# A change to a kernel

A Trainium2 kernel in raw Bass. Each change is traced through the code before it is run; then its result is given, and at the end why.

## The inputs

From the reference program:

~~~python
kernel_name = 'mk_xattn_seq_d4_seqx_r4_a7ee6d'
~~~

The reference program's inputs, by name, type and shape:

~~~text
x: float32 [16, 100, 256]
ctx_1024: float32 [16, 361, 256]
mask_BxS2_bf1: bool [16, 361]
L0_xattn_wq: float32 [256, 256]
L0_xattn_bq: float32 [256]
L0_xattn_wk: float32 [256, 256]
L0_xattn_bk: float32 [256]
L0_xattn_wv: float32 [256, 256]
L0_xattn_bv: float32 [256]
L0_xattn_wo: float32 [256, 256]
L0_xattn_bo: float32 [256]
L0_xattn_ln1_g: float32 [256]
L0_xattn_ln1_b: float32 [256]
L0_xattn_ln2_g: float32 [256]
L0_xattn_ln2_b: float32 [256]
L0_xattn_w1: float32 [256, 1024]
L0_xattn_b1: float32 [1024]
L0_xattn_w2: float32 [1024, 256]
L0_xattn_b2: float32 [256]
L1_xattn_wq: float32 [256, 1024]
L1_xattn_wk: float32 [256, 1024]
L1_xattn_wv: float32 [256, 1024]
L1_xattn_wo: float32 [1024, 256]
L1_xattn_norm_w: float32 [256]
L2_xattn_Wq: float32 [256, 1024]
L2_xattn_Wk: float32 [256, 1024]
L2_xattn_Wv: float32 [256, 1024]
L2_xattn_Wo: float32 [1024, 256]
L2_xattn_ln_gamma: float32 [256]
L2_xattn_ln_beta: float32 [256]
L3_xattn_Wq: float32 [256, 256]
L3_xattn_bq: float32 [256]
L3_xattn_Wk: float32 [256, 256]
L3_xattn_bk: float32 [256]
L3_xattn_Wv: float32 [256, 256]
L3_xattn_bv: float32 [256]
L3_xattn_Wo: float32 [256, 256]
L3_xattn_bo: float32 [256]
L3_xattn_gq: float32 [256]
L3_xattn_betaq: float32 [256]
L3_xattn_gkv: float32 [256]
L3_xattn_betakv: float32 [256]
~~~

## The kernel

This version passes the check below. Parts that the changes do not touch are left out, as marked.

~~~python
import concourse.bass as bass
from concourse import mybir
from contextlib import ExitStack
fp32 = mybir.dt.float32
f32r = mybir.dt.float32r
u8 = mybir.dt.uint8
ALU = mybir.AluOpType
ACT = mybir.ActivationFunctionType
AX = mybir.AxisListType
B, SQ, SK, E, H = 16, 100, 361, 256, 16
KE = E // 128
KV_TILES = -(-SK // 128)
KV_ROWS = [min(128, SK - 128 * t) for t in range(KV_TILES)]
SKP = 128 * KV_TILES
SKE = SK + SK % 2
# ... lines 16 to 31 left out
def build(nc, a, consts, out):
    stack = ExitStack()
    with stack:
# ... lines 35 to 38 left out
        def sem(name):
            return stack.enter_context(nc.semaphore(name))
        X = sb("X", [SQ, B, E])
# ... lines 42 to 45 left out
        ROWS = sb("ROWS", [SQ, 5, E])
        W_RAW = sb("W_RAW", [128, 3, 2048])
        WO = sb("WO", [128, 2048])
        C = sb("C", [128, 2, KV_TILES, E])
# ... lines 50 to 61 left out
        strips_dram = nc.dram_tensor("strips", (2, 4, 32, 4, SKE), fp32, kind="Internal").ap()
# ... lines 63 to 74 left out
        w_in = {n: [sem(f"{n}_w{c}_in") for c in range(3)] for n in names}
        wo_in = {n: sem(f"{n}_wo_in") for n in names}
        def raw(c, n):
            return W_RAW[:, c, 0:KE * n].rearrange("p (k n) -> p k n", k=KE)
        def load_weights(eng, n):
            if n == "ffn":
                eng.dma_start(raw(0, FF), a["L0_xattn_w1"].rearrange("(k p) n -> p k n", p=128)).then_inc(w_in[n][0], 16)
# ... lines 82 to 84 left out
            for c, which in enumerate("kvq"):
                eng.dma_start(raw(c, width), a[up + which].rearrange("(k p) n -> p k n", p=128)).then_inc(w_in[n][c], 16)
        def load_output_weights(eng, n):
            if n == "ffn":
                src = a["L0_xattn_w2"]
            elif n in ("L1", "L2"):
                src = a["L1_xattn_wo" if n == "L1" else "L2_xattn_Wo"]
            else:
                eng.dma_start(WO[:, 0:KE * E].rearrange("p (k n) -> p k n", k=KE),
                              a[n + ("_xattn_wo" if n == "L0" else "_xattn_Wo")].rearrange("(k p) n -> p k n", p=128)).then_inc(wo_in[n], 16)
                return
            eng.dma_start(WO[:, :].rearrange("p (t n) -> p t n", t=8),
                          src.rearrange("(t p) n -> p t n", p=128)).then_inc(wo_in[n], 16)
        def load_context(eng, n, slot, s_in):
# ... lines 99 to 122 stand in the diff
                eng.memset(MV[:, :, :], 1.0)
        PASSED[:] = [sem("passed")]
        S = {k: sem("ffn_" + k) for k in
             ("high_w", "low_w", "product", "taken", "rounded", "split", "summed", "added", "stats", "moments", "powers", "rstd", "normed")}
        s_out = sem("out_written")
        NZ = {k: sem("narrow_" + k) for k in
             ("made", "scored", "maxed", "exped", "turned", "unloaded_even", "unloaded_odd",
              "k_high", "k_low", "q_high", "q_low", "x_high", "x_low", "c_high", "c_low", "v_taken", "po_taken", "inverse", "scaled",
              "o_taken", "added", "x_stats", "x_moments", "x_power", "x_rstd", "x_normed", "out_biased",
              "c_stats", "c_moments", "c_power", "c_rstd", "c_normed",
              "gain", "doubled_even", "doubled_odd", "w_high", "w_low", "biased", "bias_scaled", "bias_spread", "bo_made", "ones", "padded")}
        strips_out = [sem(f"narrow_strips{n}_out") for n in range(2)]
        strips_in = [sem(f"narrow_strips{n}_in") for n in range(2)]
        kept_out = [sem(f"narrow_kept{n}_out") for n in range(2)]
        kept_in = [sem(f"narrow_kept{n}_in") for n in range(2)]
        narrow_sems = (NZ, strips_out, strips_in, kept_out, kept_in)
        def clear_narrow(sp):
            for z in [*NZ.values(), *strips_out, *strips_in, *kept_out, *kept_in]:
                sp.sem_clear(z)
        def narrow_layer(nm):
            first = nm == "L0"
            NSLOT = 4
            WK, WV, WQ = 0, 512, 1024
            QUADS = 6
            Z, strips_out, strips_in, kept_out, kept_in = narrow_sems
            here = ExitStack()
            def local(name, shape, dt=fp32):
                return here.enter_context(nc.sbuf_tensor(f"{nm}_{name}", shape, dt))
            WH, WL = local("WH", [128, 2048], f32r), local("WL", [128, 2048], f32r)
            RAWD = local("RAWD", [128, KE, 512])
            CTH2, CTL2 = local("CTH", [128, 2, KE, SKE], f32r), local("CTL", [128, 2, KE, SKE], f32r)
            KS = local("KS", [128, 2, 2, 2, SKE], f32r)
            KA = local("KA", [128, 2, NSLOT, SKE], f32r)
# ... lines 156 to 158 left out
            XN = local("XN", [SQ, 2, E])
            XTH, XTL = local("XTH", [128, KE, 2 * SQ], f32r), local("XTL", [128, KE, 2 * SQ], f32r)
            P = local("P", [SQ, 8, SKP])
# ... lines 162 to 167 left out
                return PT[:, g % QUADS, :]
            def w(W, at, width, k, n0, n1):
                return W[:, at + width * k + n0:at + width * k + n1]
            def jobs_at(s, q):
# ... lines 172 to 210 stand in the diff
                kind, s, n = key
                return {"K": lambda: (Z["k_low"], 2 * s + n + 1), "V": lambda: (Z["v_taken"], 2 * s + n + 1),
                        "C": lambda: (Z["c_low"], KE * s + n + 1), "X": lambda: (Z["x_low"], s // 2 + 1),
                        "Q": lambda: (Z["q_low"], 2 * s + n + 1), "P": lambda: (Z["po_taken"], s + 1),
                        "N": lambda: (Z["scaled"], s + 1), "M": lambda: (Z["o_taken"], s + 1), "O": lambda: (Z["added"], s + 1),
                        "B": lambda: (Z["bo_made"], 1), "W": lambda: (Z["biased"], 1)}[kind]()
            def bank(key):
                return PJ[job_no[key] % 2]
# ... lines 219 to 236 stand in the diff
                            sp.dma_start(kept_dram[s, part], half[:, s % 2, :, 0:SK].bitcast(fp32)).then_inc(kept_out[s % 2], 16)
                    def fetch(s):
                        for part, half in enumerate((CTH2, CTL2)):
                            sp.dma_start(half[:, s % 2, :, 0:SK].bitcast(fp32), kept_dram[s, part]).then_inc(kept_in[s % 2], 16)
# ... lines 241 to 255 stand in the diff
                        sp.wait_ge(Z["w_low"], 3)
# ... lines 257 to 278 stand in the diff
                def _(pe):
                    def begin(key):
                        n = job_no[key]
                        if n >= 2:
                            pe.wait_ge(*taken(order[n - 2]))
                        return PJ[n % 2]
                    def product3(dst, pairs):
                        todo = [x for lh, ll, rh, rl in pairs for x in ((lh, rh), (lh, rl), (ll, rh))]
                        for n, (l, r) in enumerate(todo):
                            last = nc.tensor.matmul(dst, l, r, start=n == 0, stop=n == len(todo) - 1)
                        last.then_inc(Z["made"], 1)
                    def context_ready(s):
                        if first:
                            pe.wait_ge(Z["c_low"], KE * (s + 1))
                        else:
                            pe.wait_ge(kept_in[s % 2], 32 * (s // 2 + 1))
# ... lines 295 to 301 stand in the diff
                        for n in range(8):
                            c, t = (n // 2, n % 2) if n < 4 else (2, n - 4)
                            b = nm + ("cb" if c < 2 else "xb")
                            for k in range(KE):
                                l = raw(c, E)[:, k, 128 * t:128 * t + 128] if c < 2 else RAWD[:, k, 128 * t:128 * t + 128]
                                last = nc.tensor.matmul(dst[:, n:n + 1], l, col(b, k), start=k == 0, stop=k == KE - 1)
                        last.then_inc(Z["made"], 1)
                    def context_turn(key):
                        _, s, k = key
                        pe.wait_ge(Z["c_normed"], s + 1)
                        dst = begin(key)
                        for t, r in enumerate(KV_ROWS):
                            last = nc.tensor.transpose(dst[:, 128 * t:128 * t + r], CN[0:r, s % 2, t, 128 * k:128 * k + 128], ident[0:r, 0:r])
                        last.then_inc(Z["made"], 1)
                    def keys(key):
# ... lines 317 to 321 left out
                    def values(key):
                        _, s, n = key
                        context_ready(s)
                        pe.wait_ge(Z["w_low"], 2)
                        dst = begin(key)
                        for t in ((0, 1) if n == 0 else (2,)):
                            r = KV_ROWS[t]
                            todo = [x for k in range(KE) for lh, ll in [[c[:, s % 2, k, 128 * t:128 * t + r] for c in (CTH2, CTL2)]]
                                    for rh, rl in [[w(W, WV, E, k, 0, E) for W in (WH, WL)]] for x in ((lh, rh), (lh, rl), (ll, rh))]
                            at = E * (t % 2)
                            for m, (x, y) in enumerate(todo):
                                last = nc.tensor.matmul(dst[0:r, at:at + E], x, y, start=m == 0, stop=m == len(todo) - 1)
                        last.then_inc(Z["made"], 1)
                    def query_turn(key):
                        s = key[1]
                        pe.wait_ge(Z["x_normed"], s // 2 + 1)
                        dst = begin(key)
                        for k in range(KE):
                            for v in range(2):
                                last = nc.tensor.transpose(dst[:, 2 * SQ * k + SQ * v:2 * SQ * k + SQ * v + SQ], XN[:, v, 128 * k:128 * k + 128],
                                                           ident[0:SQ, 0:SQ])
                        last.then_inc(Z["made"], 1)
                    def queries(key):
                        _, s, t = key
                        pe.wait_ge(Z["x_low"], s // 2 + 1)
# ... lines 347 to 366 stand in the diff
                        dst = begin(key)
                        for q in range(NSLOT):
                            last = nc.tensor.transpose(dst[0:SQ, 128 * q:128 * q + 128], PC[:, SQ * q:SQ * q + SQ], ident)
                        last.then_inc(Z["made"], 1)
                    def output_turn(key):
                        s = key[1]
                        pe.wait_ge(Z["scaled"], s + 1)
                        dst = begin(key)
                        for k in range(KE):
                            last = nc.tensor.transpose(dst[:, SQ * k:SQ * k + SQ], ON[:, 128 * k:128 * k + 128], ident[0:SQ, 0:SQ])
                        last.then_inc(Z["made"], 1)
                    def project(key):
                        s = key[1]
                        pe.wait_ge(Z["o_taken"], s + 1)
                        dst = begin(key)
                        for k in range(KE):
                            last = nc.tensor.matmul(dst[0:SQ, 0:E], OT[:, k, :], WO[:, E * k:E * k + E], start=k == 0, stop=k == KE - 1)
                        last.then_inc(Z["made"], 1)
                    def output_bias(key):
                        pe.wait_ge(Z["bias_spread"], 1)
                        pe.wait_ge(wo_in[nm], 16)
                        dst = begin(key)
                        for k in range(KE):
# ... lines 390 to 400 stand in the diff
                        v = SQ * (s % 2)
                        for Q_, rows in ((QA, 32), (QB, 16)):
                            for j in range(4):
                                r = slice(32 * j, 32 * j + rows)
                                last = nc.tensor.matmul(PSB[0:SQ, j, 0:SKE], Q_[r, s // 2 % 2, q, v:v + SQ], KA[r, s % 2, q, :],
                                                        start=rows == 32, stop=rows == 16)
                        last.then_inc(Z["scored"], 1)
                    def turn(g, i):
                        pe.wait_ge(Z["exped"], 4 * g + 2 * i + 2)
                        if i:
                            pe.wait_ge(Z["unloaded_even"], g + 1)
                        elif g:
                            pe.wait_ge(Z["unloaded_odd"], g)
                        for n in range(2):
                            for t in range(KV_TILES):
                                last = nc.tensor.transpose(PPB[:, n, SQ * t:SQ * t + SQ], P[:, (4 * g + 2 * i + n) % 8, 128 * t:128 * t + 128],
# ... lines 417 to 422 stand in the diff
                        a_, b_ = jobs_at(s, q)
                        g = NSLOT * s + q
                        if 1 <= g <= NSLOT * B:
                            turn(g - 1, 0)
# ... lines 427 to 435 left out
                def _(act):
                    def split_high(c):
                        gain = nm + "cg"
                        act.wait_ge(w_in[nm][c], 16)
                        if first and c == 0:
                            act.wait_ge(s_vec, 16)
# ... lines 442 to 446 left out
                        for k in range(KE):
                            src = RAWD[:, k, :] if c == 2 else raw(c, E)[:, k, :]
                            last = nc.scalar.activation(w(WH, at, n, k, 0, n), src, ACT.Identity, bias=0.0, scale=GQ[:, k:k + 1] if c == 2 else col(gain, k))
                        last.then_inc(Z["w_high"], 1)
                    def double(k):
                        act.wait_ge(w_in[nm][2], 16)
# ... lines 453 to 455 left out
                    def evict(key, dst, src, done, **kw):
                        act.wait_ge(Z["made"], job_no[key] + 1)
                        nc.scalar.activation(dst, src, ACT.Identity if "bias" in kw else ACT.Copy, **kw).then_inc(Z[done], 1)
                    def keys(key):
                        _, s, t = key
# ... lines 461 to 467 stand in the diff
                        if n == 0:
                            evict(key, VN[:, s % 2, 0:2, :, 0:16], bank(key)[:, 0:2 * E].rearrange("p (t h d) -> p t h d", t=2, h=H), "v_taken")
                        else:
                            evict(key, VN[0:KV_ROWS[2], s % 2, 2, :, 0:16], bank(key)[0:KV_ROWS[2], 0:E].rearrange("p (h d) -> p h d", h=H), "v_taken")
                    def context(key):
                        _, s, k = key
                        if s >= 2:
                            act.wait_ge(kept_out[s % 2], 32 * (s // 2))
                        evict(key, CTH2[:, s % 2, k, 0:SK], bank(key)[:, 0:SK], "c_high")
                    def queries(key):
                        _, s, t = key
                        evict(key, QA[:, s // 2 % 2, t, :], bank(key)[:, 0:2 * SQ], "q_high", bias=BIAS[:, 4 + t:5 + t], scale=1.0)
                    def job(key):
                        kind, s, n = key
                        if kind == "K":
                            keys(key)
                        elif kind == "V":
                            values(key)
                        elif kind == "C":
                            context(key)
                        elif kind == "X":
                            evict(key, XTH[:, :, :].rearrange("p k n -> p (k n)"), bank(key)[:, 0:4 * SQ], "x_high")
                        elif kind == "Q":
                            queries(key)
                        elif kind == "P":
                            evict(key, PC[:, :], bank(key)[:, 0:4 * SQ], "po_taken")
                        elif kind == "M":
                            evict(key, OT[:, 0:KE, :].rearrange("p k n -> p (k n)"), bank(key)[:, 0:KE * SQ], "o_taken")
# ... lines 496 to 502 left out
                    def unload(g):
                        act.wait_ge(Z["turned"], 2 * g + 1)
                        if g >= QUADS:
                            act.wait_ge(Z["made"], job_no["P", (g - QUADS) // NSLOT, 0] + 1)
                        nc.scalar.activation(pt(g)[:, 0:2 * KV_TILES * SQ].rearrange("p (n c) -> p n c", n=2), PPB[:, :, 0:KV_TILES * SQ],
# ... lines 508 to 521 stand in the diff
                        turns = 1 <= g <= NSLOT * B
                        if turns:
                            unload(g - 1)
                        if s < B:
                            exponential(g, 0)
# ... lines 527 to 535 left out
                def _(dve):
                    def split_low(c):
                        dve.wait_ge(Z["w_high"], c + 1)
                        at, n = ((WK, E), (WV, E), (WQ, 512))[c]
                        for k in range(KE):
                            src = RAWD[:, k, :] if c == 2 else raw(c, E)[:, k, :]
# ... lines 542 to 544 left out
                    def double(k):
                        dve.wait_ge(w_in[nm][2], 16)
# ... lines 547 to 549 left out
                    def biases(key):
                        dve.wait_ge(Z["made"], job_no[key] + 1)
                        at = VEC_COLS[nm + "bk"]
                        nc.vector.tensor_tensor(BIAS[:, :], bank(key)[:, 0:8], VEC[:, at:at + 8], ALU.add).then_inc(Z["biased"], 1)
# ... lines 554 to 557 left out
                    def plain_low(key, lo, hi, src, high, n, low):
                        dve.wait_ge(Z[high], n)
                        nc.vector.tensor_tensor(lo, src, hi.bitcast(fp32), ALU.subtract).then_inc(Z[low], 1)
                    def biased_low(key, lo, hi, src, bias, high, n, low):
                        dve.wait_ge(Z[high], n)
                        nc.vector.scalar_tensor_tensor(out=lo, in0=src, scalar=bias, in1=hi.bitcast(fp32), op0=ALU.add, op1=ALU.subtract).then_inc(Z[low], 1)
                    def normal(key):
                        s = key[1]
                        src = bank(key)[0:SQ, 0:512].rearrange("p (h r) -> p h r", h=H)
                        dve.wait_ge(Z["made"], job_no[key] + 1)
                        nc.vector.reciprocal(RDEN[:, :], src[:, :, 16]).then_inc(Z["inverse"], 1)
                        dve.wait_ge(Z["inverse"], s + 1)
                        if s:
                            dve.wait_ge(Z["made"], job_no["M", s - 1, 0] + 1)
                        nc.vector.tensor_tensor(ON[:, :].rearrange("p (h d) -> p h d", h=H), src[:, :, 0:16], RDEN[:, :].unsqueeze(2).to_broadcast([SQ, H, 16]),
                                                ALU.mult).then_inc(Z["scaled"], 1)
                    def finish(key):
                        s = key[1]
                        x = X[:, s, :]
                        dve.wait_ge(Z["made"], job_no[key] + 1)
                        dve.wait_ge(Z["out_biased"], s + 1)
                        nc.vector.tensor_tensor(x, bank(key)[0:SQ, 0:E], x, ALU.add).then_inc(Z["added"], 1)
                    def job(key):
# ... lines 581 to 587 stand in the diff
                                       2 * s + n + 1, "q_low")
                        elif kind == "C":
                            if s >= 2:
                                dve.wait_ge(kept_out[s % 2], 32 * (s // 2))
                            plain_low(key, CTL2[:, s % 2, n, 0:SK], CTH2[:, s % 2, n, 0:SK], bank(key)[:, 0:SK], "c_high", KE * s + n + 1, "c_low")
                        elif kind == "X":
# ... lines 594 to 599 left out
                        elif kind == "B":
                            dve.wait_ge(Z["made"], job_no[key] + 1)
                            if first:
                                dve.wait_ge(s_rows, 16 * len(row_src))
                            nc.vector.tensor_tensor(BO[:, :], bank(key)[0:SQ, 0:E], ROWS[:, 0 if first else 4, :], ALU.add).then_inc(Z["bo_made"], 1)
                        elif kind == "W":
                            biases(key)
                    def maximum(g, i):
                        s, q = divmod(g, NSLOT)
                        dve.wait_ge(Z["scored"], g + 1)
                        nc.vector.tensor_reduce(MX[:, s % 2, 4 * q + 2 * i:4 * q + 2 * i + 2], PSB[0:SQ, 2 * i:2 * i + 2, 0:SK], AX.X, ALU.max,
                                                negate=True).then_inc(Z["maxed"], 1)
                    def unload(g):
                        dve.wait_ge(Z["turned"], 2 * g + 2)
                        if g >= QUADS:
                            dve.wait_ge(Z["made"], job_no["P", (g - QUADS) // NSLOT, 0] + 1)
                        nc.vector.tensor_copy(pt(g)[:, 2 * KV_TILES * SQ:4 * KV_TILES * SQ].rearrange("p (n c) -> p n c", n=2),
                                              PPB[:, :, 0:KV_TILES * SQ]).then_inc(Z["unloaded_odd"], 1)
                    def context_stats(s, t):
                        if t == 0:
                            dve.wait_ge(s_c[s % 2], 32 * (s // 2 + 1))
# ... lines 621 to 623 left out
                    def context_moments(s):
                        dve.wait_ge(Z["c_stats"], s + 1)
                        if s:
                            dve.wait_ge(Z["c_normed"], s)
                        for t, r in enumerate(KV_ROWS):
# ... lines 629 to 634 stand in the diff
                    def x_moments(u):
                        dve.wait_ge(Z["x_stats"], u // 2 + 1)
                        for v in range(2):
                            last = nc.vector.bn_aggr(MV[0:SQ, 4 + v, :], BN[0:SQ, 4 + v, :])
                        last.then_inc(Z["x_moments"], 1)
                    def x_norm(u):
                        dve.wait_ge(Z["x_rstd"], u // 2 + 1)
                        if u:
                            dve.wait_ge(Z["made"], job_no["X", u - 2, 0] + 1)
                        for v in range(2):
                            last = nc.vector.tensor_scalar(XN[:, v, :], X[:, u + v, :], MV[0:SQ, 4 + v, 0:1], RS[0:SQ, 4 + v:5 + v], ALU.subtract, ALU.mult)
                        last.then_inc(Z["x_normed"], 1)
                    if first:
                        for t in range(KV_TILES):
# ... lines 649 to 655 stand in the diff
                    x_stats(0)
# ... lines 657 to 675 stand in the diff
                    x_norm(2)
                    if first:
                        for t in range(KV_TILES):
                            context_stats(2, t)
                        context_moments(2)
                    for s, q in SLOTS:
                        a_, b_ = jobs_at(s, q)
# ... lines 683 to 706 left out
                def _(pool):
                    def context_norm(s):
# ... lines 709 to 713 left out
                        if s >= 2:
                            pool.wait_ge(Z["made"], job_no["C", s - 2, KE - 1] + 1)
# ... lines 716 to 745 left out
        def feed_forward():
            G = 4
# ... lines 748 to 752 left out
            WH, WL = local("WH", [128, KE * FF], f32r), local("WL", [128, KE * FF], f32r)
# ... lines 754 to 757 left out
            P = local("P", [SQ, G, E])
            banks = [*PJ, *PS_, *PP, PO[0]]
            nb = len(banks)
            HID, TURN, OUT = KE, KE + nf, KE + nf + KE
# ... lines 762 to 767 left out
            with nc.Block() as block:
# ... lines 769 to 775 left out
                def _(pe):
                    pe.sem_inc(S["taken"], nb)
                    def begin(i, n):
                        pe.wait_ge(S["taken"], i * per + (n + 1))
                        return banks[n % nb]
                    def turn(i, n0, group):
                        pe.wait_ge(S["normed"], group + 1)
                        for k in range(KE):
                            bank = begin(i, n0 + k)
# ... lines 785 to 789 left out
                    def body(i, last_group):
                        pe.wait_ge(S["split"], i * KE + KE)
                        for t in range(nf):
                            bank = begin(i, HID + t)
# ... lines 794 to 802 left out
                        for g in range(G):
                            bank = begin(i, (TURN if last_group else OUT) + g)
# ... lines 805 to 879 left out
        def wide_layers():
            NS, HP = 2 * B, H // 2
# ... lines 882 to 896 left out
            WH, WL = local("WH", [128, 6144], f32r), local("WL", [128, 6144], f32r)
# ... lines 898 to 900 left out
            V = local("V", [128, KV_TILES * 1024])
            T32 = local("T32", [128, 2, SKE])
            SH, AC = local("SH", [128, 2, SKE]), local("AC", [128, 2, SKE])
            COSM, SINM, MF = local("COSM", [128, SKE]), local("SINM", [128, SKE]), local("MF", [128, SKE])
# ... lines 905 to 907 left out
            XN = local("XN", [SQ, 2, E])
            XTH, XTL = local("XTH", [128, KE, 2 * SQ], f32r), local("XTL", [128, KE, 2 * SQ], f32r)
            P = local("P", [SQ, 4, SKP])
# ... lines 911 to 916 left out
            def jobs_at(s, p):
                after_scores, after_turn, after_weigh = [], [], []
                if s + 1 < NS:
                    after_scores.append(("K", s + 1, p))
                if s % 2 and s + 1 < NS:
                    after_turn.append(("Q", s + 1, p))
                if s % 2 == 0 and p == 7 and s + 2 < NS:
                    after_turn.append(("X", s + 2, 0))
                if p == 1 and s > 0:
                    after_turn += [("R", s - 1, 0), ("R", s - 1, 1)]
                if p == 2 and s > 0:
                    after_turn.append(("O", s - 1, 0))
                if p in (3, 4, 5) and s < NS:
                    after_turn.append(("V", s, 3 + p - 3))
                if p in (5, 6, 7) and s + 1 < NS:
                    after_weigh.append(("V", s + 1, p - 5))
                return after_scores, after_turn, after_weigh
            SLOTS = [(s, p) for s in range(NS) for p in range(HP)] + [(NS, p) for p in range(3)]
            FIRST = [("X", 0, 0)] + [("K", 0, p) for p in range(HP)] + [("Q", 0, p) for p in range(HP)] + [("V", 0, c) for c in range(3)]
            job_no = {k: n for n, k in enumerate(FIRST + [k for sl in SLOTS for part in jobs_at(*sl) for k in part])}
            order = list(job_no)
# ... lines 938 to 954 left out
            def bank(key):
                return PJ[job_no[key] % 2]
# ... lines 957 to 967 left out
            with nc.Block() as block:
# ... lines 969 to 996 left out
                def _(pe):
                    def begin(key):
                        n = job_no[key]
                        if n >= 2:
                            pe.wait_ge(*taken(order[n - 2]))
                        return PJ[n % 2]
# ... lines 1003 to 1007 left out
                    def keys(key):
# ... lines 1009 to 1014 left out
                    def values(key):
                        _, s, n = key
                        part, t = divmod(n, KV_TILES)
                        r, c = KV_ROWS[t], s % 2
                        pe.wait_ge(Z["w_low"], chunks_needed(key))
                        product3(begin(key)[0:r, 0:512], [(CTH2[:, c, k, 128 * t:128 * t + r], CTL2[:, c, k, 128 * t:128 * t + r],
                                                           w(WH, "V", k, 512 * part, 512 * part + 512),
                                                           w(WL, "V", k, 512 * part, 512 * part + 512)) for k in range(KE)])
                    def query_turn(key):
# ... lines 1024 to 1028 left out
                        dst = begin(key)
                        for k in range(KE):
                            for v in range(2):
                                src = X[:, s - B + v, :] if rope(s) else XN[:, v, :]
# ... lines 1033 to 1035 left out
                    def queries(key):
# ... lines 1037 to 1041 left out
                    def spread(key):
                        _, s, r = key
                        pe.wait_ge(Z["repeated"], s + 1)
                        dst = begin(key)
# ... lines 1046 to 1049 left out
                    def project(key):
# ... lines 1051 to 1054 left out
                        dst = begin(key)
# ... lines 1056 to 1058 left out
                    def job(key):
                        {"K": keys, "V": values, "X": query_turn, "Q": queries, "R": spread, "O": project}[key[0]](key)
# ... lines 1061 to 1085 left out
                    def weigh(g):
                        s, p = divmod(g, HP)
                        part, at = divmod(p, 4)
                        pe.wait_ge(Z["v_taken"], 6 * s + 3 * part + 3)
                        if s:
                            pe.wait_ge(Z["scaled"], 2 * s - 1 + part)
                        pe.wait_ge(Z["unloaded_even"], g + 1)
                        pe.wait_ge(Z["unloaded_odd"], g + 1)
                        for c, r in enumerate(KV_ROWS):
                            for i in range(2):
                                h = 2 * p + i
                                last = nc.tensor.matmul(PO[part][64 * i:64 * i + 64, SQ * at:SQ * at + SQ],
                                                        V[0:r, 1024 * c + 64 * h:1024 * c + 64 * h + 64],
                                                        PT[0:r, (2 * g + i) % 4, SQ * c:SQ * c + SQ], start=c == 0, stop=c == KV_TILES - 1)
                        last.then_inc(Z["weighed"], 1)
# ... lines 1101 to 1120 left out
                def _(act):
# ... lines 1122 to 1162 left out
                    def values(key):
                        _, s, n = key
                        part, t = divmod(n, KV_TILES)
                        r = KV_ROWS[t]
                        act.wait_ge(Z["made"], job_no[key] + 1)
                        if s:
                            act.wait_ge(Z["weighed"], HP * (s - 1) + 4 * part + 4)
                        nc.scalar.activation(V[0:r, 1024 * t + 512 * part:1024 * t + 512 * part + 512], bank(key)[0:r, 0:512],
                                             ACT.Copy).then_inc(Z["v_taken"], 1)
# ... lines 1172 to 1176 left out
                    def job(key):
                        kind = key[0]
                        if kind in "KQ":
                            key_or_query(key, None)
                        elif kind == "V":
                            values(key)
                        elif kind == "X":
                            plain_high(key, XTH[:, :, :].rearrange("p k n -> p (k n)"), 4 * SQ, "x_high")
                        elif kind == "R":
                            spread(key)
# ... lines 1187 to 1234 left out
                def _(dve):
                    def split_low(c):
                        l, m, _, _ = CHUNKS[c]
                        dve.wait_ge(Z["w_high"], c + 1)
                        hi, lo, src = chunk_of(WH, c), chunk_of(WL, c), raw_chunk(c)
# ... lines 1240 to 1270 left out
                            nc.vector.tensor_tensor(KL[:, p, :], AC[:, r % 2, 0:SKE], KH[:, p, :].bitcast(fp32), ALU.subtract).then_inc(Z["k_low"], 1)
# ... lines 1272 to 1286 left out
                    def query_turn(key):
# ... lines 1288 to 1290 left out
                    def job(key):
                        if key[0] in "KQ":
                            key_or_query(key)
                        elif key[0] == "X":
                            query_turn(key)
                        elif key[0] == "O":
                            finish(key)
# ... lines 1298 to 1305 left out
                        nc.vector.tensor_copy(PT[:, (2 * g) % 4, :], PP[0][:, 0:KV_TILES * SQ]).then_inc(Z["unloaded_even"], 1)
# ... lines 1307 to 1346 left out
                    def x_norm(s):
                        dve.wait_ge(Z["x_rstd"], s // 2 + 1)
                        if s:
                            dve.wait_ge(Z["made"], job_no["X", s - 2, 0] + 1)
                        for v in range(2):
                            last = nc.vector.tensor_scalar(XN[:, v, :], X[:, s + v, :], RS[0:SQ, 4 + v:5 + v], None, ALU.mult)
                        last.then_inc(Z["x_normed"], 1)
# ... lines 1354 to 1412 left out
                def _(pool):
# ... lines 1414 to 1441 left out
                    def rotate(key):
                        r = turn_no[key]
                        slot, n = r % 2, SKE if key[0] == "K" else 2 * SQ
                        src, ac, sh, c, t = T32[:, slot, 0:n], AC[:, slot, 0:n], SH[:, slot, 0:n], COSM[:, :], SINM[:, :]
                        if key[0] == "Q":
                            src, ac, sh = [x.rearrange("p (v q) -> p v q", v=2) for x in (src, ac, sh)]
# ... lines 1448 to 1499 left out
        for v, src in zip(("cg", "cb", "xg", "xb"), names):
# ... lines 1501 to 1506 left out
    for v, src in (("g2", "L0_xattn_ln2_g"), ("b2n", "L0_xattn_ln2_b"), ("b1", "L0_xattn_b1"), ("nw", "L1_xattn_norm_w")):
# ... lines 1508 to 1532 left out
~~~

## The check

Each version is built for the chip and then run in the instruction-level simulator with its race detector on. The run must end, and the outputs must be finite and agree with the reference within bounds. A version can fail by a data race, a semaphore race, a deadlock, NaN or inf, wrong values, a read of memory that it has not written, or a refusal by the build. The simulator fills memory that was never written with NaN and refuses most reads of bytes that still belong to an earlier tile. The race detector takes semaphore waits and drains, with what follows from them, as order. Queue order serves between TensorE's matmuls and transposes, except in the row-tile case below; on another engine it does not order a compute instruction's write after an earlier compute instruction's read, whatever the distance. It also counts as data races, when nothing orders them, two engines on one PSUM bank and 32-partition quadrant, reads included; two matmuls from different row tiles of one tiling mode into one bank and quadrant; and two Pool instructions in which different Q7 cores both read or both write the same 16 partitions, the cores being counted from each operand's start partition. A wait on an engine's compute instruction covers its earlier compute instructions. Most reads of SBUF or PSUM bytes last written under another tensor's name are refused, padding included.

## Change 1, to the kernel above

~~~diff
--- before.py
+++ after.py
@@ -99,24 +99,18 @@
             eng.dma_start(C[:, slot, 0:2, :], a["ctx_1024"][n, 0:256, :].rearrange("(t p) f -> p t f", p=128)).then_inc(s_in[slot], 16)
             eng.dma_start(C[0:KV_ROWS[2], slot, 2, :], a["ctx_1024"][n, 256:SK, :]).then_inc(s_in[slot], 16)
         s_c = [sem(f"context{n}_in") for n in range(2)]
-        s_con, s_x, s_vec, s_rows = sem("con_in"), sem("x_in"), sem("vectors_in"), sem("rows_in")
+        s_con, s_vec, s_rows = sem("con_in"), sem("vectors_in"), sem("rows_in")
+        s_x = [sem(f"x{n}_in") for n in range(2)]
         with nc.Block() as block:
             row_src = ["L0_xattn_bo", "L0_xattn_b2", "L2_xattn_ln_gamma", "L2_xattn_ln_beta", "L3_xattn_bo"]
             @block.sync
             def _(eng):
                 load_context(eng, 0, 0, s_c)
                 load_weights(eng, "L0")
-                load_context(eng, 1, 1, s_c)
-                eng.dma_start(X[:, :, :], a["x"].rearrange("b s f -> s b f")).then_inc(s_x, 16)
-                for r, src in enumerate(row_src):
-                    eng.dma_start(ROWS[:, r, :], a[src].rearrange("(o n) -> o n", o=1).broadcast_to([SQ, E])).then_inc(s_rows, 16)
-                eng.wait_ge(s_x, 16)
             @block.scalar
             def _(eng):
                 eng.dma_start(CON[:, :], consts).then_inc(s_con, 16)
                 eng.dma_start(VEC[:, :], a["vectors"]).then_inc(s_vec, 16)
-                eng.wait_ge(s_vec, 16)
-                eng.wait_ge(s_con, 16)
             @block.vector
             def _(eng):
                 eng.memset(HALF[:, :], -0.5)
@@ -172,39 +166,46 @@
                 a_, b_ = [], []
                 if q == 0:
                     if s + 1 < B:
-                        a_.append(("K", s + 1, 0))
-                        b_.append(("K", s + 1, 1))
+                        a_.append(("K", s + 1, 1))
+                    if s >= 2:
+                        b_.append(("O", s - 2, 0))
+                    if s % 2 and s + 1 < B:
+                        b_.append(("Q", s + 1, 1))
+                    if s % 2 == 0 and 2 <= s < B:
+                        b_.append(("Q", s, 3))
                     if s % 2 == 0 and s + 2 < B:
                         b_.append(("X", s + 2, 0))
-                elif q == 1:
-                    a_.append(("P", s - 1, 0) if s else ("B", 0, 0))
-                    if s % 2 and s + 1 < B:
-                        b_.append(("Q", s + 1, 2))
-                elif q == 2:
+                elif q == 1 and s <= B:
+                    if s == 0:
+                        a_.append(("B", 0, 0))
+                    else:
+                        a_.append(("P1", s - 1, 0))
+                        b_.append(("P", s - 1, 0))
+                elif q == 2 and s <= B:
                     if s:
                         a_.append(("N", s - 1, 0))
                     if s + 1 < B:
                         a_.append(("V", s + 1, 0))
                     if first and s + 2 < B:
                         b_ += [("C", s + 2, 0), ("C", s + 2, 1)]
-                    if s % 2 == 0 and s + 2 < B:
-                        b_.append(("Q", s + 2, 0))
-                else:
+                elif q == 3 and s <= B:
                     if s:
                         a_.append(("M", s - 1, 0))
                     if s + 1 < B:
                         a_.append(("V", s + 1, 1))
-                    if s:
-                        b_.append(("O", s - 1, 0))
                     if s % 2 == 0 and s + 2 < B:
-                        b_.append(("Q", s + 2, 1))
+                        a_.append(("Q", s + 2, 0))
                     if s % 2 and s + 1 < B:
-                        b_.append(("Q", s + 1, 3))
+                        a_.append(("Q", s + 1, 2))
+                    if s + 2 < B:
+                        b_.append(("K", s + 2, 0))
                 return a_, b_
-            SLOTS = [(s, q) for s in range(B + 1) for q in range(NSLOT)]
+            SLOTS = [(s, q) for s in range(B + 1) for q in range(NSLOT)] + [(B + 1, 0)]
             ctx0, ctx1 = [[("C", n, k) for k in range(KE)] if first else [] for n in range(2)]
-            FIRST = ([("W", 0, 0)] + ctx0 + [("K", 0, 0), ("K", 0, 1), ("X", 0, 0), ("V", 0, 0), ("V", 0, 1)] + [("Q", 0, t) for t in range(4)] + ctx1)
-            order = FIRST + [k for sl in SLOTS for part in jobs_at(*sl) for k in part]
+            FIRST = ([("W", 0, 0)] + ctx0 + [("K", 0, 0), ("K", 0, 1), ("X", 0, 0)] + ctx1 + [("Q", 0, t) for t in range(4)]
+                     + [("V", 0, 0), ("V", 0, 1), ("K", 1, 0)])
+            lead = 1 + len(ctx0) + 3
+            order = FIRST + [k for sl in SLOTS for part in jobs_at(*sl) for k in part if k[0] != "P1"]
             job_no = {k: n for n, k in enumerate(order)}
             assert len(job_no) == len(order)
             def taken(key):
@@ -219,18 +220,19 @@
             with nc.Block() as block:
                 @block.sync
                 def _(sp):
-                    def strips(s):
-                        sp.wait_ge(Z["k_low"], 2 * s + 2)
+                    def strips(s, t):
+                        sp.wait_ge(Z["k_low"], 2 * s + t + 1)
                         if s >= 2:
-                            sp.wait_ge(strips_in[s % 2], 16 * (s // 2))
+                            sp.wait_ge(strips_in[s % 2], 32 * (s // 2 - 1) + 16 * (t + 1))
                         for u in range(2):
                             for part in range(2):
-                                sp.dma_start(strips_dram[s % 2, :, 16 * part:16 * part + 16, u:4:2, :],
-                                             KS[64 * u:64 * u + 64, s % 2, part, :, :].bitcast(fp32)).then_inc(strips_out[s % 2], 16)
-                        sp.wait_ge(strips_out[s % 2], 64 * (s // 2 + 1))
+                                sp.dma_start(strips_dram[s % 2, :, 16 * part:16 * part + 16, 2 * t + u, :],
+                                             KS[64 * u:64 * u + 64, s % 2, part, t, :].bitcast(fp32)).then_inc(strips_out[s % 2], 16)
+                        sp.wait_ge(strips_out[s % 2], 128 * (s // 2) + 64 * (t + 1))
                         if s >= 2:
-                            sp.wait_ge(Z["scored"], NSLOT * (s - 1))
-                        sp.dma_start(KA[:, s % 2, :, :].bitcast(fp32), strips_dram[s % 2].rearrange("j r q n -> (j r) q n")).then_inc(strips_in[s % 2], 16)
+                            sp.wait_ge(Z["scored"], NSLOT * (s - 2) + 2 * t + 2)
+                        sp.dma_start(KA[:, s % 2, 2 * t:2 * t + 2, :].bitcast(fp32),
+                                     strips_dram[s % 2, :, :, 2 * t:2 * t + 2, :].rearrange("j r q n -> (j r) q n")).then_inc(strips_in[s % 2], 16)
                     def keep(s):
                         sp.wait_ge(Z["c_low"], KE * (s + 1))
                         for part, half in enumerate((CTH2, CTL2)):
@@ -241,15 +243,25 @@
                     def store(s):
                         sp.wait_ge(Z["added"], s + 1)
                         sp.dma_start(out[s], X[:, s, :]).then_inc(s_out, 16)
-                    if not first:
+                    if first:
+                        sp.dma_start(X[:, 0:2, :], a["x"][0:2].rearrange("b s f -> s b f")).then_inc(s_x[0], 16)
+                        load_context(sp, 1, 1, s_c)
+                        load_output_weights(sp, nm)
+                        sp.dma_start(X[:, 2:B, :], a["x"][2:B].rearrange("b s f -> s b f")).then_inc(s_x[1], 16)
+                        for r, src in enumerate(row_src):
+                            sp.dma_start(ROWS[:, r, :], a[src].rearrange("(o n) -> o n", o=1).broadcast_to([SQ, E])).then_inc(s_rows, 16)
+                        sp.wait_ge(Z["c_normed"], 1)
+                        load_context(sp, 2, 0, s_c)
+                    else:
                         fetch(0)
                         fetch(1)
-                    load_output_weights(sp, nm)
+                        load_output_weights(sp, nm)
+                    strips(0, 0)
+                    strips(0, 1)
                     if first:
-                        for n in range(2):
-                            sp.wait_ge(Z["c_normed"], n + 1)
-                            load_context(sp, n + 2, n, s_c)
-                    strips(0)
+                        sp.wait_ge(Z["c_normed"], 2)
+                        load_context(sp, 3, 1, s_c)
+                    strips(1, 0)
                     if first:
                         keep(0)
                         keep(1)
@@ -257,22 +269,25 @@
                         sp.wait_ge(Z["made"], job_no["W", 0, 0] + 1)
                         load_weights(sp, "ffn")
                     for s in range(B):
+                        if not first and s + 2 < B:
+                            sp.wait_ge(Z["made"], job_no["V", s, 1] + 1)
+                            fetch(s + 2)
                         if s + 1 < B:
-                            strips(s + 1)
+                            strips(s + 1, 1)
                         if first and s + 4 < B:
                             sp.wait_ge(Z["c_normed"], s + 3)
                             load_context(sp, s + 4, s % 2, s_c)
                         if first and s + 2 < B:
                             keep(s + 2)
-                        if not first and s + 2 < B:
-                            sp.wait_ge(Z["made"], job_no["V", s, 1] + 1)
-                            fetch(s + 2)
-                        if not first and s:
-                            store(s - 1)
+                        if s + 2 < B:
+                            strips(s + 2, 0)
+                        if not first and s >= 2:
+                            store(s - 2)
                     if first:
                         for n in range(2):
                             sp.wait_ge(kept_out[n], 32 * (B // 2))
                     else:
+                        store(B - 2)
                         store(B - 1)
                         sp.wait_ge(s_out, 16 * B)
                 @block.tensor
@@ -295,7 +310,8 @@
                     def biases(key):
                         pe.wait_ge(Z["doubled_even"], 1)
                         pe.wait_ge(Z["doubled_odd"], 1)
-                        pe.wait_ge(s_vec, 16)
+                        if first:
+                            pe.wait_ge(s_vec, 16)
                         for c in range(2):
                             pe.wait_ge(w_in[nm][c], 16)
                         dst = begin(key)
@@ -347,20 +363,21 @@
                         pe.wait_ge(Z["w_low"], 3)
                         product3(begin(key)[:, 0:2 * SQ], [(w(WH, WQ, 512, k, 128 * t, 128 * t + 128), w(WL, WQ, 512, k, 128 * t, 128 * t + 128),
                                                             XTH[:, k, :], XTL[:, k, :]) for k in range(KE)])
-                    def weigh(key):
+                    def weigh(key, half):
                         s = key[1]
                         pe.wait_ge(Z["v_taken"], 2 * s + 2)
                         pe.wait_ge(Z["ones"], 1)
-                        pe.wait_ge(Z["unloaded_even"], NSLOT * (s + 1))
-                        pe.wait_ge(Z["unloaded_odd"], NSLOT * (s + 1))
-                        dst = begin(key)
-                        for q in range(NSLOT):
+                        pe.wait_ge(Z["unloaded_even"], NSLOT * s + 2 * half + 2)
+                        pe.wait_ge(Z["unloaded_odd"], NSLOT * s + 2 * half + 2)
+                        dst = begin(key) if half == 0 else bank(key)
+                        for q in (2 * half, 2 * half + 1):
                             for t, r in enumerate(KV_ROWS):
                                 for j in range(4):
                                     at = SQ * (KV_TILES * j + t)
                                     last = nc.tensor.matmul(dst[32 * j:32 * j + 32, SQ * q:SQ * q + SQ], VN[0:r, s % 2, t, 4 * q + j, :],
                                                             pt(NSLOT * s + q)[0:r, at:at + SQ], start=t == 0, stop=t == KV_TILES - 1)
-                        last.then_inc(Z["made"], 1)
+                        if half:
+                            last.then_inc(Z["made"], 1)
                     def normal_turn(key):
                         s = key[1]
                         pe.wait_ge(Z["po_taken"], s + 1)
@@ -390,11 +407,11 @@
                             last = nc.tensor.matmul(dst[0:SQ, 0:E], OT[:, KE + k, :], WO[:, E * k:E * k + E], start=k == 0, stop=k == KE - 1)
                         last.then_inc(Z["made"], 1)
                     def job(key):
-                        {"W": biases, "C": context_turn, "K": keys, "V": values, "X": query_turn, "Q": queries, "P": weigh, "N": normal_turn,
+                        {"W": biases, "C": context_turn, "K": keys, "V": values, "X": query_turn, "Q": queries, "P1": lambda k: weigh(("P",) + k[1:], 0), "P": lambda k: weigh(k, 1), "N": normal_turn,
                          "M": output_turn, "O": project, "B": output_bias}[key[0]](key)
                     def scores(s, q):
                         g = NSLOT * s + q
-                        pe.wait_ge(strips_in[s % 2], 16 * (s // 2 + 1))
+                        pe.wait_ge(strips_in[s % 2], 32 * (s // 2) + 16 * (q // 2 + 1))
                         pe.wait_ge(Z["q_low"], 2 * (s - s % 2) + q + 1)
                         if g:
                             pe.wait_ge(Z["exped"], 4 * g)
@@ -417,6 +434,8 @@
                                                            ident[0:SQ, 0:SQ])
                         last.then_inc(Z["turned"], 1)
                     pe.wait_ge(Z["padded"], 1)
+                    if first:
+                        pe.wait_ge(s_con, 16)
                     for key in FIRST:
                         job(key)
                     for s, q in SLOTS:
@@ -461,7 +480,7 @@
                         if key == ("K", 0, 0):
                             act.wait_ge(Z["bias_scaled"], 1)
                         if s >= 2:
-                            act.wait_ge(strips_out[s % 2], 64 * (s // 2))
+                            act.wait_ge(strips_out[s % 2], 128 * (s // 2 - 1) + 64 * (t + 1))
                         evict(key, KS[:, s % 2, 0, t, :], bank(key)[:, 0:SKE], "k_high", bias=BIAS[:, t:t + 1], scale=1.0)
                     def values(key):
                         _, s, n = key
@@ -508,14 +527,12 @@
                                              ACT.Copy).then_inc(Z["unloaded_even"], 1)
                     split_high(0)
                     double(0)
-                    if first:
-                        for key in FIRST[1:3]:
-                            job(key)
+                    for key in FIRST[1:lead]:
+                        job(key)
                     split_high(1)
                     split_high(2)
-                    for key in FIRST[1:]:
-                        if not (key[0] == "C" and key[1] == 0):
-                            job(key)
+                    for key in FIRST[lead:]:
+                        job(key)
                     for s, q in SLOTS:
                         a_, b_ = jobs_at(s, q)
                         g = NSLOT * s + q
@@ -581,7 +598,7 @@
                         kind, s, n = key
                         if kind == "K":
                             if s >= 2:
-                                dve.wait_ge(strips_out[s % 2], 64 * (s // 2))
+                                dve.wait_ge(strips_out[s % 2], 128 * (s // 2 - 1) + 64 * (n + 1))
                             biased_low(key, KS[:, s % 2, 1, n, :], KS[:, s % 2, 0, n, :], bank(key)[:, 0:SKE], BIAS[:, n:n + 1], "k_high", 2 * s + n + 1, "k_low")
                         elif kind == "Q":
                             biased_low(key, QB[:, s // 2 % 2, n, :], QA[:, s // 2 % 2, n, :], bank(key)[:, 0:2 * SQ], BIAS[:, 4 + n:5 + n], "q_high",
@@ -629,6 +646,8 @@
                             last = nc.vector.bn_aggr(MV[0:r, t, :], BN[0:r, t, :])
                         last.then_inc(Z["c_moments"], 1)
                     def x_stats(u):
+                        if first:
+                            dve.wait_ge(s_x[min(u, 1)], 16)
                         for v in range(2):
                             last = nc.vector.bn_stats(BN[0:SQ, 4 + v, :], X[:, u + v, :])
                         last.then_inc(Z["x_stats"], 1)
@@ -649,7 +668,6 @@
                             context_stats(0, t)
                         context_moments(0)
                         dve.wait_ge(s_vec, 16)
-                        dve.wait_ge(s_x, 16)
                     at = VEC_COLS[nm + "xg"]
                     nc.vector.tensor_scalar(GQ[:, :], VEC[:, at:at + KE], 0.25, None, ALU.mult).then_inc(Z["gain"], 1)
                     double(1)
@@ -657,19 +675,18 @@
                     x_moments(0)
                     biases(("W", 0, 0))
                     split_low(0)
+                    x_norm(0)
+                    for key in FIRST[1:lead]:
+                        job(key)
                     if first:
-                        for key in FIRST[1:3]:
-                            job(key)
                         for t in range(KV_TILES):
                             context_stats(1, t)
                         context_moments(1)
-                    x_norm(0)
                     split_low(1)
                     dve.wait_ge(Z["gain"], 1)
                     split_low(2)
-                    for key in FIRST[1:]:
-                        if not (key[0] == "C" and key[1] == 0):
-                            job(key)
+                    for key in FIRST[lead:]:
+                        job(key)
                     nc.vector.memset(VN[:, :, :, :, 16:32].rearrange("p s t h r -> p (s t h) r"), 1.0).then_inc(Z["ones"], 1)
                     x_stats(2)
                     x_moments(2)
~~~

### Trace

1. The diff, hunk by hunk.
 - Preamble: `s_x` becomes two semaphores. The loads of context 1, X and ROWS leave the block, along with the waits on `s_x`, `s_vec` and `s_con`.
 - `jobs_at`, `SLOTS`, `FIRST`, `lead`: PJ job order changes, "P1" is added, O moves to (s+2, 0), K(s+2, 0) moves to (s, 3), and a slot (B+1, 0) is added.
 - `strips(s, t)`: split in halves over KS, `strips_dram`, KA, `strips_out`, `strips_in` and `scored`.
 - SP program: new loads, and the order of fetch, keep, strips and store.
 - PE: `s_vec` only if first, `weigh` in halves, new `scores` threshold, `s_con` wait.
 - ACT: K's `strips_out` threshold and FIRST cut at `lead`.
 - DVE: K's threshold, `s_x[min(u,1)]` in `x_stats`, `x_norm(0)` earlier, FIRST cut at `lead`.

2. X loads. X[:, 0:2] raises `s_x[0]` and X[:, 2:B] raises `s_x[1]`. `x_stats(0)` waits on index 0, `x_stats(2)` and later on index 1. The regions match 0:2 and 2:16, each semaphore has one DMA, and `x_norm` follows on the same engine after those waits. Closed. The Pool readers of X are in left-out lines.

3. VEC, CON, ROWS. PE waits `s_vec` and `s_con` before FIRST when `first`; ACT waits `s_vec` in `split_high(0)`; DVE waits `s_vec` before GQ; job B waits `s_rows` for 16*5. The printed users are covered. Pool's use of VEC or CON is not printed.

4. Job order and counts. K's sequence is (0,0), (0,1), (1,0) in FIRST, then (1,1) at slot (0,0), (2,0) at (0,3), (2,1) at (1,0); the last is (15,0) at (13,3), then (15,1) at (14,0). This agrees with `2 * s + n + 1` on `k_low`. Q's is (2,0) at (0,3), (2,1) at (1,0), (2,2) at (1,3), (2,3) at (2,0), giving `q_low` 5, 6, 7, 8. `scores(2,3)` needs 8 and lies three slots later. In slot (2,0) Q(2,3) precedes X(4) in `b_`, so XTH is overwritten only after X(4) is made, which covers Q(2,3)'s reads. O(0) sits at (2,0) and O(15) at (17,0), the added slot. M(s) at (s+1,3) follows O(s-1) at (s+1,0), so OT is free when ACT rewrites it. Orders hold.

5. `weigh`. P1 in `a_` of (s+1,1) calls `begin` with key P; P in `b_` uses `bank(key)`. No other PJ job lies between, and only half 1 increments `made`. Each `start` clears bits in its bank × quadrant, but every earlier (q, j) group there has already ended, and the data stays. The printed ACT and DVE branches test equality and do nothing on "P1". Unloads for 4s+4 come from slots up to (s+1,0). Sound.

6. Start-up. DVE now runs `x_norm(0)` before `context_moments(1)`. Could Pool need `c_moments` 2 before giving `x_rstd` 1? Pool's order is left out, so nothing is concluded. ACT's FIRST[1:lead] is C00, C01, K00, K01, X, with PE needing `w_low` 1 and `x_normed` 1; both come from DVE before its own FIRST part. C10 follows `split_low(2)` on DVE and `split_high(2)` on ACT, with no printed cycle.

7. `strips_out`. Each half issues four DMAs, 64 in all, and SP waits `128 * (s // 2) + 64 * (t + 1)` before any later half's DMAs. So 64 and 128 on `strips_out[0]` can come from one set only; ACT and DVE for K(2,0) wait 64 and for K(2,1) 128. Closed by SP's own wait.

8. `strips_in`. Each half ends with `sp.dma_start(KA[:, s % 2, 2 * t:2 * t + 2, :]...).then_inc(strips_in[s % 2], 16)`. For s = 0, half 0 takes it to 16 and half 1 to 32. `scores(0,0)` waits `32 * 0 + 16 * 1` = 16 and then reads KA[:, 0, 0, :]. Question: can half 1's DMA be in flight together with half 0's?

9. SP's order is `strips(0, 0)`, then `strips(0, 1)`. In `strips(0, 1)` the waits are `k_low` 2 and `strips_out[0]` 128; the `if s >= 2` waits are skipped. None of them follows from half 0's KA load completing: `strips_out` counts the stores to DRAM, and `k_low` 2 comes from DVE. So the second KA load may be issued while the first is outstanding. Both raise `strips_in[0]`.

10. Does one queue put them in order? The Trainium skill's DMA page says completion is not FIFO per issuing engine. It also says that, with two DMAs in flight on one semaphore, the later one's early engine completions can fill the count of an earlier wait. So 16 on `strips_in[0]` can be met by half 1 or by a mixture, and KA quads 0 and 1 may not have landed when `scores(0,0)` reads them.

11. A middle trip. `strips(2, 0)` in loop s = 0 issues KA with `strips_in[0]` going 32 to 48. `strips(2, 1)` in loop s = 1 waits `k_low` 6, `strips_in[0]` 32, `strips_out[0]` 256 and `scored` 4. None is 48 on `strips_in[0]`, and `scored` 4 concerns the scores of s = 0. `scores(2,0)` waits 48 and meets the same ambiguity. The last pair, s = 14, behaves alike. Also `strips(2, 0)` itself waits `strips_in[0]` at 16, meant for half 0's DRAM read, with half 1 already issued.

12. The former code had one KA load per s, and the next on that semaphore waited for the previous. Of the other shared DMA semaphores, `s_c`, `kept_in`, `kept_out`, `s_rows` and `s_out` are waited on at the full total of what is in flight. The partial count is therefore new.

13. Remaining places. KA reuse: `strips(2, 0)` waits `scored` 2, so quads 0 and 1 are read out, and half 1 waits 4. `strips(2, 0)` needs `k_low` 5 from slot (0,3), while `scores(1,2)` needs `strips(1, 1)`, which SP issued before; no cycle. `fetch(s+2)` waits V(s,1), after K(s,0) and K(s,1). Stores cover 0 to 13 in the loop, then 14 and 15, matching `s_out` 16*B. The 64-row KS pieces go to (4, 16, SKE) with q = 2t+u, as before.

14. Ranking. Data order, slots and counts hold in the printed lines. The fault that stands on the first trip and in every pair is the wait for half of `strips_in`, which either of two unordered KA loads can satisfy. The unordered KA read follows from it, but the ambiguous wait is the primary fault. The forecast is a semaphore race; what remains open is whether the detector treats same-queue loads as ordered.

Verdict before the run: it fails with a semaphore race (chance of passing: 17 in 100).

### Result

The version failed with a semaphore race.

~~~text
SemaphoreRace: PE (I-605) waits for semaphore $187 narrow_strips0_in >= 16, which can be met by SP (I-101) (incremented it to 16) and also by SP (I-108) (incremented it to 32): on hardware the wait may pass after either.
~~~

## Trying a fix

Steps 8 to 10 found this fault. PE (I-605) is the wait of `scores` for 16 on `narrow_strips0_in`; SP (I-101) and SP (I-108) are the two KA loads of `strips(0, 0)` and `strips(0, 1)`. Here, where `scores` waits for a partial count of `strips_in`, the cure tried is to issue a KA load only after the previous load on its semaphore has completed.

~~~diff
--- before.py
+++ after.py
@@ -232,4 +232,6 @@
                         if s >= 2:
                             sp.wait_ge(Z["scored"], NSLOT * (s - 2) + 2 * t + 2)
+                        if s >= 2 or t:
+                            sp.wait_ge(strips_in[s % 2], 32 * (s // 2) + 16 * t)
                         sp.dma_start(KA[:, s % 2, 2 * t:2 * t + 2, :].bitcast(fp32),
                                      strips_dram[s % 2, :, :, 2 * t:2 * t + 2, :].rearrange("j r q n -> (j r) q n")).then_inc(strips_in[s % 2], 16)
~~~

SP now waits for 16 before the load that raises `strips_in[0]` to 32, and for 32 before the one that raises it to 48, so each later increment follows the counted ones. The waits in `scores` and at the head of `strips` become unambiguous. The awaited loads are already issued, so no cycle arises, and no semaphore is added. The remaining risk is a hidden second fault, likely in Pool's left-out use of X, VEC or CON. Chance of passing: 77 in 100.

The patched version passed the check.

The pass confirms that completing each KA load before the next one on its semaphore is issued removes the race; the patched version was not run on a chip. The added wait cures the fault and leaves the halves in place. It gives up the overlap of the KA loads of half 0 and half 1 of one `s`, which write different quads; a semaphore per half would keep it. No other printed place needs the same mend.

## Why change 1 failed

The deciding rule is in the Trainium skill's DMA page: completion is not FIFO per issuing engine, and two DMAs in flight on one semaphore can together fill a wait meant for the earlier one. A chip could therefore score against KA bytes that have not landed (not run). The original kernel was protected by one KA load per `s`, with the next load on that semaphore issued only after a wait for the previous one.

The trace in hindsight. Steps 8 to 10 decided it, and they hold. Step 11's middle-trip numbers recount correctly: `k_low` 6, 32, 256, `scored` 4. Step 3 misplaces one wait: PE waits for `s_vec` inside `biases`, the first job of FIRST, not before FIRST; VEC is still waited on before PE reads it there. Step 11's last remark, on the wait for 16 at the head of `strips(2, 0)`, is no further fault if `scores(s, q)` runs in its own slot, whose call is left out: `k_low` 5, which SP awaits first, comes from K(2,0) in slot (0,3), after PE's wait for 32 in `scores(0, 2)`. By the same order the patch's added wait at t = 0 repeats an order that already holds, and the one at t = 1 is the cure. The result settles step 14's doubt for this wait: the detector does not take the increments of these two KA loads on one semaphore as ordered, though both come from SP's queue. The patched version's pass also shows, for that check, that the left-out Pool order asked about in step 6 and the Pool readers in steps 2 and 3 raise no failure.

To carry over. When one DMA per buffer is split into parts that share a semaphore, check whether any wait for a partial count can be met while a later part is already issued; here, to keep the wait for one half, each half can have its own semaphore or a completion wait between them.
